# A change to a kernel

A Trainium2 kernel in raw Bass for eight cores. Each change is traced through the code before it is run; then its result is given, and at the end why.

## The inputs

From the reference program:

~~~python
kernel_name = 'mk_prb_d1_jaxref_1024_64761f'
def setup_inputs(seed: int = 0):
    np.random.seed(seed)
    _w = jnp.asarray
    def _L0_attn_setup():
        import jax, jax.numpy as jnp
        import numpy as np
        key = jax.random.key(seed)
        ks = jax.random.split(key, 5)
        B, T, D = (4, 4096, 1024)
        x = jax.random.normal(ks[0], (B, T, D), dtype=jnp.float32)
        Wqkv = jax.random.normal(ks[1], (D, 3 * D), dtype=jnp.float32) * D ** (-0.5)
        bqkv = jax.random.normal(ks[2], (3 * D,), dtype=jnp.float32) * 0.02
        Wout = jax.random.normal(ks[3], (D, D), dtype=jnp.float32) * D ** (-0.5)
        bout = jax.random.normal(ks[4], (D,), dtype=jnp.float32) * 0.02
        return {'x': x, 'Wqkv': Wqkv, 'bqkv': bqkv, 'Wout': Wout, 'bout': bout}
    _L0_attn_in = _L0_attn_setup()
    def _L0_ffn_setup():
        import jax, jax.numpy as jnp
        import numpy as np
        D_IN, D_HID = (1024, 4096)
        def _ternary(key, shape):
            return jax.random.randint(key, shape, -1, 2).astype(jnp.float32)
        def _tlin(x, w, s):
            return jnp.einsum('bsi,oi->bso', x, w) * s
        key = jax.random.key(seed)
        ks = jax.random.split(key, 12)
        inv = lambda fan: 1.0 / np.sqrt(fan).astype(np.float32)
        return {'x': jax.random.normal(ks[0], (4, 2048, D_IN), dtype=jnp.float32), 'w1_w': _ternary(ks[1], (D_HID, D_IN)), 'w1_s': jax.random.uniform(ks[2], (D_HID,), dtype=jnp.float32) * inv(D_IN), 'w2_w': _ternary(ks[3], (D_HID, D_IN)), 'w2_s': jax.random.uniform(ks[4], (D_HID,), dtype=jnp.float32) * inv(D_IN), 'h1_w': _ternary(ks[5], (D_HID, D_HID)), 'h1_s': jax.random.uniform(ks[6], (D_HID,), dtype=jnp.float32) * inv(D_HID), 'h2_w': _ternary(ks[7], (D_HID, D_HID)), 'h2_s': jax.random.uniform(ks[8], (D_HID,), dtype=jnp.float32) * inv(D_HID), 'w3_w': _ternary(ks[9], (D_IN, D_HID)), 'w3_s': jax.random.uniform(ks[10], (D_IN,), dtype=jnp.float32) * inv(D_HID)}
    _L0_ffn_in = _L0_ffn_setup()
    _d = {
        "L0_attn_x": _L0_attn_in["x"],
        "L0_attn_Wqkv": _L0_attn_in["Wqkv"],
        "L0_attn_bqkv": _L0_attn_in["bqkv"],
        "L0_attn_Wout": _L0_attn_in["Wout"],
        "L0_attn_bout": _L0_attn_in["bout"],
        "L0_ffn_w1_w": _L0_ffn_in["w1_w"],
        "L0_ffn_w1_s": _L0_ffn_in["w1_s"],
        "L0_ffn_w2_w": _L0_ffn_in["w2_w"],
        "L0_ffn_w2_s": _L0_ffn_in["w2_s"],
        "L0_ffn_h1_w": _L0_ffn_in["h1_w"],
        "L0_ffn_h1_s": _L0_ffn_in["h1_s"],
        "L0_ffn_h2_w": _L0_ffn_in["h2_w"],
        "L0_ffn_h2_s": _L0_ffn_in["h2_s"],
        "L0_ffn_w3_w": _L0_ffn_in["w3_w"],
        "L0_ffn_w3_s": _L0_ffn_in["w3_s"],
    }
    _x0 = _d["L0_attn_x"]
    _d["L0_attn_x"] = jax.random.normal(jax.random.fold_in(jax.random.key(seed), 1), (4, 4096, 1024), dtype=_x0.dtype)
    del _x0
    return _d
~~~

## The kernel

This version passes the check below. Parts that the changes do not touch are left out, as marked.

~~~python
import numpy as np
import ml_dtypes
import concourse.bass as bass
import concourse.mybir as mybir
from concourse.bass_utils import run_bass_kernel_spmd
from contextlib import ExitStack
F32 = mybir.dt.float32
BF16 = mybir.dt.bfloat16
F16 = mybir.dt.float16
AF = mybir.ActivationFunctionType
ALU = mybir.AluOpType
B, T, D, H = 4, 4096, 1024, 4096
NCORES = 8
TT = 1024
DC = D // 128
# ... lines 16 to 22 left out
MSCALE = 0.0625
# ... lines 24 to 28 left out
NG = 36
OPERAND = [
# ... lines 31 to 39 left out
class Ring:
    def __init__(self):
        self.items = []
        self.at = {}
    def add(self, key):
        self.at[key] = len(self.items)
# ... lines 46 to 65 left out
    place, before, last = {}, {}, {}
    def use(key, *banks):
        place[key] = banks
        before[key] = []
# ... lines 70 to 101 left out
def build_program():
# ... lines 103 to 116 left out
    out_h = nc.dram_tensor("out_fm", [D, T // 2], F32, kind="ExternalOutput").ap()
    part_h = nc.dram_tensor("part_fm", [D, T // 2], F32).ap()
    xn1_h = nc.dram_tensor("xn1", [128, DC * TT], F16).ap()
    RING = ring_order()
    PLACE, BEFORE = psum_order()
    with ExitStack() as ctx:
        en = ctx.enter_context
        cst = en(nc.sbuf_tensor("cst", [128, 168], F32))
# ... lines 125 to 129 left out
        tb = en(nc.sbuf_tensor("tb", [128, 512], F32))
        tu = en(nc.sbuf_tensor("tu", [128, 512], F32))
        ps = en(nc.psum_tensor("ps", [128, 4096], F32))
        BK, BV, BO, S1C, S2C, H1C, H2C, S3C = 8, 16, 24, 32, 64, 96, 128, 160
        def block(b, lo=0, n=8192):
            return blk[:, b * 8192 + lo:b * 8192 + lo + n]
        def chunk(b, c, n=1):
            return block(b, c * 512, n * 512)
        def f32_at(b, lo, n):
            return block(b, lo // 2, 2 * n).bitcast(F32)
        def at(lo, n):
            return blk[:, lo:lo + n]
        ones_b, ones_f, eye = ones_sb[:, 0:128].bitcast(BF16), ones_sb[:, 128:256], ones_sb[:, 256:384]
        xt = [at(g * ROWLEN, ROWLEN) for g in range(NCH)]
        xt_ones = at(0, NCH * ROWLEN).rearrange("p (g e) -> p g e", g=NCH)[:, :, D:ROWLEN]
        wk = [at(33024 + kc * 1024, 1024) for kc in range(DC)]
        xs = [at(lo, 2048).bitcast(F32) for lo in (33024, 35072, 37120, 39168, 51456, 53504, 65552, 67600)]
        xT = [at(lo, 1024) for lo in (45856, 46880, 47904, 48928, 69648, 70672)]
        kt = [at(57344 + u * 2052, 2052) for u in range(4)]
        mixed = [block(10, i * 1024, 1024) for i in range(DC)]
        mixed_bias, mix_buf = at(51456, 1024), [at(52480, 1024), at(53504, 1024)]
        unread = at(49952, 1026).bitcast(BF16)[:, 0:1025]
        kp = [at(51456 + j * 1024, 1024).bitcast(BF16) for j in range(3)]
        kp_odd = tu[:, :].bitcast(BF16)
        rq_b = at(54528, 2048).bitcast(F32)
        small = at(56576, 512).bitcast(F32)
        mv, rstd, nmr, nsq, root = (small[:, lo:lo + n] for lo, n in ((0, 64), (64, 32), (96, 32), (128, 32), (160, 32)))
        bn = [small[:, 192 + 12 * j:204 + 12 * j] for j in range(2)]
        rsum, bias_sq = small[:, 216:217], small[:, 217:218]
        rsum_h = at(57088, 2)[:, 0:1]
        mrow = {}
        lo = 41216
        for i in range(DC):
            mrow[i] = at(lo, row_width(i))
            lo += row_width(i) + 1
        pbuf = [[at(45856 + (2 * j + n) * 1024, 1024) for n in range(2)] for j in range(2)]
# ... lines 166 to 169 left out
        temps = {"a": (ta[:, :], tb[:, :], tu[:, :]),
                 "b": tuple(at(51456 + j * 1024, 1024).bitcast(F32) for j in range(3))}
        x_sums = [block(4), block(10)]
        pt = [f32_at(1, j * 2048, 512) for j in range(8)]
        ot = [f32_at(3, j * 2048, 512) for j in range(8)]
        def sil(t, q):
            lo = 6144 + (11, 12, 21, 22).index(q) * 512
            return x_sums[t][:, lo:lo + 512]
# ... lines 178 to 180 left out
            return x_sums[t][:, (n - 2) * 2048:(n - 1) * 2048].rearrange("p (c t) -> p c t", c=4)
        def rows(buf, c, n=TT):
            return buf[:, c * n:(c + 1) * n]
        def slot(pos, n=2048):
            return ring[:, (pos % NR) * 2048:(pos % NR) * 2048 + n]
        def area(key):
            banks = PLACE[key]
            return ps[:, banks[0] * 512:(banks[-1] + 1) * 512]
        def halves(key):
            return [ps[:, b * 512:(b + 1) * 512] for b in PLACE[key]]
# ... lines 191 to 196 stand in the diff
        s_x = [sem(f"s_x{j}") for j in range(NXS)]
        s_kt = [sem(f"s_kt{u}") for u in range(4)]
        s_wk = sem("s_wk")
        s_tp, s_G, s_ev, s_U, s_kq, s_bb = sem("s_tp"), sem("s_G"), sem("s_ev"), sem("s_U"), sem("s_kq"), sem("s_bb")
        s_form = sem("s_form")
        s_Bk, s_Bv, s_B, s_kb = sem("s_Bk"), sem("s_Bv"), sem("s_B"), sem("s_kb")
        s_fill = sem("s_fill")
        s_w = [sem(f"s_w{j}") for j in range(NR)]
        s_xo = [sem(f"s_xo{j}") for j in range(4)]
        s_po = [sem(f"s_po{j}") for j in range(4)]
        s_save = sem("s_save")
        s_load = sem("s_load")
        s_pt = [sem(f"s_pt{j}") for j in range(8)]
        s_ot = [sem(f"s_ot{j}") for j in range(8)]
        s_nrm, s_wo, s_row, s_Y, s_Z, s_kv = sem("s_nrm"), sem("s_wo"), sem("s_row"), sem("s_Y"), sem("s_Z"), sem("s_kv")
        s_mm = {kind: sem("s_mm_" + kind) for kind in ("k", "q")}
        s_W = {k: sem(f"s_W{k}") for k in range(1, 8)}
        s_first, s_u2, s_U3 = sem("s_first"), sem("s_u2"), sem("s_U3")
        s_d = {q: sem(f"s_d{q}") for q in (11, 12, 22)}
        s_sil = {q: sem(f"s_sil{q}") for q in (11, 12, 21, 22)}
        s_h = {q: sem(f"s_h{q}") for q in (11, 12, 21, 22)}
        s_ws, s_xT, s_wot = sem("s_ws"), sem("s_xT"), sem("s_wot")
        s_P = {k: sem(f"s_P{k}") for k in range(1, 8)}
        s_take, s_sqq, s_xt, s_mrow = sem("s_take"), sem("s_sqq"), sem("s_xt"), sem("s_mrow")
        s_vln, s_rstd, s_kln, s_root = sem("s_vln"), sem("s_rstd"), sem("s_kln"), sem("s_root")
        s_qln, s_rq = sem("s_qln"), sem("s_rq")
        s_a = sem("s_a")
# ... lines 224 to 229 stand in the diff
        s_T = {n: sem(f"s_T{n}") for n in range(1, 5)}
        s_b, s_u3, s_c22, s_c21, s_c12 = sem("s_b"), sem("s_u3"), sem("s_c22"), sem("s_c21"), sem("s_c12")
        s_y = {q: sem(f"s_y{q}") for q in (11, 12, 21, 22)}
        def own_tile(g):
            return xn_buf[g // 8 % 2].rearrange("p (c t) -> p c t", c=DC)[:, :, g % 8 * 128:(g % 8 + 1) * 128]
        def group_of(t, layer, j):
            return t * NG + LAYER_BASE[layer] + j
        def where(G):
            t, g = divmod(G, NG)
            layer = 0 if g < 16 else 1 if g < 32 else 2
            return t, layer, g - LAYER_BASE[layer]
        def result_count(G):
            t, layer, j = where(G)
            return t * 32 + LAYER_BASE[layer] + j + 1
        def y_count(G):
            t, layer, j = where(G)
            return t * 4 + j + 1
        def t_count(t, layer, q):
            return t * 12 + layer * 4 + q + 1
        def taken(key):
# ... lines 250 to 262 left out
            if kind == "Y" and n == 0:
                return s_p, KV_ORDER.index(0) + 1
            if kind in ("Y", "Z"):
                return s_py if kind == "Y" else s_pz, [j for j in KV_ORDER if j].index(n) + 1
            return s_diag, 1
        def unit_count(t, u):
            return t * 16 + u + 1
# ... lines 270 to 273 left out
        def ring_done(pos):
            kind, i, n = RING.items[pos]
# ... lines 276 to 283 left out
            if kind == "A11":
# ... lines 285 to 288 left out
        for pos, (kind, _, _) in enumerate(RING.items):
# ... lines 290 to 292 left out
        def landed(eng, key):
            pos = RING.at[key]
            eng.wait_ge(s_w[pos % NR], fills[pos])
            return slot(pos)
        def weight_source(kind, i, n):
# ... lines 298 to 303 left out
            quarter = ("A11", "A21", "A22", "A12").index(kind)
            layer, j = where(n)[1:]
            return (h1, h2, w3)[layer][j * 4 + quarter, :, :]
        def pool_program(po):
# ... lines 308 to 310 left out
            def load(key):
                pos = RING.at[key]
                po.dma_start(out=slot(pos), in_=weight_source(*key)).then_inc(s_w[pos % NR], 16)
            for pos, (kind, i, n) in enumerate(RING.items):
# ... lines 315 to 322 left out
                if (kind, i, n) == ("w1", 0, 0):
                    po.wait_ge(s_xt, NCH)
                    for u in range(4):
                        po.dma_start(out=at(33024 + u * 2048, 2048), in_=wqkv[4 + u, :, :]).then_inc(s_wk, 16)
# ... lines 327 to 330 left out
                if pos >= NR:
                    po.wait_ge(*ring_done(pos - NR))
                    if RING.items[pos - NR][0] == "S1":
                        po.wait_ge(s_S[2], ring_done(pos - NR)[1])
                load((kind, i, n))
        def out_rows(j, q):
            return j + (4 if q in (21, 22) else 0)
        Y = [(t, j, q) for t in range(2) for j in range(4) for q in (11, 22, 21, 12)]
        Y_AT = {key: n for n, key in enumerate(Y)}
        def y_place(t, j, q):
            r, col = out_rows(j, q), t * TT + (512 if q in (12, 22) else 0)
            return slice(r * 128, (r + 1) * 128), slice(col, col + 512)
        def sp_program(sp):
            def load_tokens(g):
                sp.dma_start(out=xs[g % NXS], in_=xt_hbm[g * 128:(g + 1) * 128, :]).then_inc(s_x[g % NXS], 16)
            for g in range(NXS):
                if g in (2, 3, 4):
                    sp.wait_ge(s_kt[g - 1], 16)
                load_tokens(g)
                if g == 0:
                    sp.dma_start(out=ones_sb[:, :], in_=ones_h).then_inc(s_one, 16)
            for g in range(NXS, NCH):
                sp.wait_ge(s_xt, g - NXS + 1)
                load_tokens(g)
                if g == 8:
                    sp.dma_start(out=cst[:, :], in_=consts).then_inc(s_ini, 16)
            sp.wait_ge(s_ev, 16)
            sp.dma_start(out=xn1_h, in_=xn_buf[1]).then_inc(s_save, 16)
            sp.wait_ge(s_save, 16)
            sp.wait_ge(s_mm["q"], 2 * DC)
            def load_x(n):
                t, c = divmod(n, DC)
                if n >= 4:
                    sp.wait_ge(s_po[n % 4], 16 * (n // 4))
                sp.dma_start(out=xo[n % 4], in_=x_hbm[c * 128:(c + 1) * 128, t * TT:(t + 1) * TT]
                             ).then_inc(s_xo[n % 4], 16)
            sp.wait_ge(s_kb, 1)
            for n in range(3):
                load_x(n)
            for n in range(2 * DC):
                t, c = divmod(n, DC)
                sp.wait_ge(s_add, n + 1)
                sp.dma_start(out=part_h[c * 128:(c + 1) * 128, t * TT:(t + 1) * TT], in_=xo[n % 4]
# ... lines 374 to 376 left out
            for j in range(4):
                sp.wait_ge(s_po[j], 64)
            def load_part(n):
                t, j, q = Y[n]
                r, col = y_place(t, j, q)
                sp.dma_start(out=pt[n % 8], in_=part_h[r, col]).then_inc(s_pt[n % 8], 16)
            for t in range(2):
                sp.wait_ge(s_P[7], group_of(t, 1, 15) + 1)
                if t == 0:
                    sp.wait_ge(s_P[2], group_of(0, 1, 15) + 1)
                    sp.dma_start(out=xn_buf[0], in_=xn1_h).then_inc(s_load, 16)
                for n in range(16 * t, 16 * t + 8):
                    load_part(n)
                for n in range(16 * t, 16 * t + 16):
# ... lines 391 to 401 stand in the diff
                    pe.wait_ge(*taken(old))
            def gram_step(i, e):
                out, width = area(("G", 0, i)), row_width(i)
                w = kt[e // 2][:, e % 2 * 1026:e % 2 * 1026 + 1025]
                for lo in range(0, width, 512):
                    hi = min(lo + 512, width)
                    m = pe.matmul(out[:, lo:hi], w[:, i * 128:(i + 1) * 128], w[:, i * 128 + lo:i * 128 + hi],
                                  start=(e == 0), stop=(e == DC - 1))
                if e == DC - 1:
                    m.then_inc(s_G, 1)
            def weights_gram():
# ... lines 413 to 422 left out
                for n, i in enumerate(FORMS[4:8]):
# ... lines 424 to 435 left out
            def key_form(g):
# ... lines 437 to 439 left out
                for i in range(DC):
# ... lines 441 to 446 left out
                    for b in range(3):
                        lo, hi = max(i * 128, b * 512), min((b + 1) * 512, D + 1)
                        if lo < hi:
                            m = pe.matmul(out[:, lo:hi], left, mrow[i][:, lo - i * 128:hi - i * 128],
# ... lines 451 to 453 left out
            def query(s, oc):
# ... lines 455 to 458 left out
                for kc in range(DC):
                    w = slot(RING.at[("q", 0, kc // 2)])
                    lo = kc % 2 * 1024 + oc * 128
# ... lines 462 to 498 left out
            def sums_of_column(j):
                for kind in ("Y", "Z") if j else ("Y",):
# ... lines 501 to 512 left out
                    m.then_inc(s_Y if kind == "Y" else s_Z, 1)
            def add_up(m):
                pe.wait_ge(s_p, m + 1)
                part = pbuf[m % 2][0]
# ... lines 517 to 539 left out
            def firsts(t, u):
                for w, kind in (("a", "w1"), ("b", "w2")):
                    landed(pe, (kind, t, u))
                    if u >= 2:
                        pe.wait_ge(s_sil[21] if w == "a" else s_h[21], unit_count(t, u - 2))
                    elif t == 0:
                        room(("chain", 0, u))
                    else:
                        last = group_of(0, 2, 3)
                        if u == 0:
                            pe.wait_ge(s_y[11], y_count(last))
                            pe.wait_ge(s_c21, last + 1)
                        else:
                            pe.wait_ge(s_c12, last + 1)
# ... lines 554 to 579 left out
            def fifths(t, u):
                if t == 0 and u == 0:
                    room(("fifth", 0, 0))
# ... lines 583 to 621 left out
            def attention_out(n, u):
                s, oc = divmod(n, DC)
                pe.wait_ge(s_wot, 64)
                w = wo_sb[oc // 2]
                if n == WO_TILES[u][0]:
                    pe.wait_ge(s_d[11], pair_count("b", 0, u - 1))
                else:
                    pe.wait_ge(s_add, n)
                for kc in range(DC):
                    if oc == 0:
                        pe.wait_ge(s_qk, s * DC + kc + 1)
                    for h in range(2):
                        m = pe.matmul(ps[:, (4 + h) * 512:(5 + h) * 512],
                                      w[:, kc * 256 + oc % 2 * 128:kc * 256 + (oc % 2 + 1) * 128],
# ... lines 636 to 644 stand in the diff
                            pe.wait_ge(s_g[quad], t * 32 + LAYER_BASE[layer - 1] + kc + 1)
                        else:
                            pe.wait_ge(s_h[quad], unit_count(t, kc))
                    if j == 0 and k >= 4 and kc % 4 == 0:
                        pe.wait_ge(s_T[{4: 4, 5: 1, 6: 2, 7: 3}[k]], t_count(t, layer, kc // 4))
# ... lines 650 to 662 stand in the diff
                g = G % NG
                if g == 0:
                    pe.wait_ge(s_sil[21], unit_count(t, 14))
                    pe.wait_ge(s_h[21], unit_count(t, 14))
                else:
                    if where(G - 1)[1] < 2:
                        pe.wait_ge(s_g[11], result_count(G - 1))
                    else:
                        pe.wait_ge(s_y[11], y_count(G - 1))
                w = landed(pe, ("A11", t, g))
                product(1, G, w, True)
                if g > 0:
                    finish(G - 1)
# ... lines 676 to 701 stand in the diff
                    transpose_chunk(g + 2)
                key_form(g)
            for s in range(2):
                for oc in range(DC):
                    query(s, oc)
                    if oc in (3, 5, 7):
                        norm_pair(s, oc // 2 - 1)
                    if (s, oc) == (1, 0):
                        norm_pair(0, 3)
            for n, i in enumerate(ROWS):
# ... lines 712 to 714 left out
            for v in range(4):
                landed(pe, ("v", 0, v))
            bias_part()
            for m, j in enumerate(KV_ORDER):
                sums_of_column(j)
                if m > 1:
                    add_up(m - 2)
            add_up(len(KV_ORDER) - 2)
            for t in range(2):
# ... lines 724 to 729 stand in the diff
                ac.wait_ge(s_ag, 2 * m + 2)
                ac.activation(r, mv[:, 4 * m + 1:4 * m + 4:2], AF.Ln, bias=f32(EPS)).then_inc(s_vln, 1)
                ac.wait_ge(s_vln, m + 1)
                ac.activation(r, r, AF.Exp, scale=f32(-0.5)).then_inc(s_rstd, 1)
            def normalise(g):
                ac.wait_ge(s_nmr, g // 2 + 1)
                ac.activation(xt[g][:, 0:D], xs[g % NXS], AF.Identity, bias=nmr[:, g:g + 1],
                              scale=rstd[:, g:g + 1]).then_inc(s_xt, 1)
            def take_form(i):
                ac.wait_ge(s_G, FORMS.index(i) + 1)
                src = area(("G", 0, i))
                ac.activation(mrow[i][:, 0:128], src[:, 0:128], AF.Identity)
                ac.activation(mrow[i][:, 128:row_width(i)], src[:, 128:row_width(i)], AF.Identity,
                              scale=f32(2.0)).then_inc(s_U, 1)
            def take_chunk(g):
                ac.wait_ge(s_tp, g + 1)
                src = area(("T", 0, g)).bitcast(F16).rearrange("p (c t) -> p c t", c=DC)
# ... lines 747 to 752 left out
                ac.activation(dst, src, AF.Identity).then_inc(s_ev, 1)
            def key_roots():
# ... lines 755 to 758 left out
                ac.activation(root, root, AF.Exp, scale=f32(-0.25)).then_inc(s_root, 1)
            def query_norm(s):
# ... lines 761 to 765 left out
                ac.activation(rq_b, rq_b, AF.Exp, scale=f32(-0.5)).then_inc(s_rq, 1)
            def take_q(s, oc):
# ... lines 768 to 771 left out
                ac.activation(dst, area(("q", s, oc)), AF.Identity, bias=cst[:, oc:oc + 1]).then_inc(s_take, 1)
# ... lines 773 to 779 left out
            def take_row(i):
                ac.wait_ge(s_row, ROWS.index(i) + 1)
                ac.activation(mrow[i], area(("row", 0, i))[:, 0:row_width(i)], AF.Identity,
                              scale=MSCALE).then_inc(s_mrow, 1)
# ... lines 784 to 786 left out
            def copy_first(w, t, u):
                ac.wait_ge(s_W[1], pair_count(w, t, u))
                if t + u:
                    ac.wait_ge(s_sil[11] if w == "a" else s_h[11], unit_count(t, u) - 1)
                ac.activation(temps[w][0], chain(w, t, u), AF.Identity).then_inc(s_first, 1)
            def copy_second(w, t, u):
                ac.wait_ge(s_W[6], pair_count(w, t, u))
                if t + u:
                    ac.wait_ge(s_sil[12] if w == "a" else s_h[12], unit_count(t, u) - 1)
                ac.activation(temps[w][1], chain(w, t, u), AF.Identity).then_inc(s_u2, 1)
            def copy_third(w, t, u):
                ac.wait_ge(s_W[7], pair_count(w, t, u))
                if t + u:
                    ac.wait_ge(s_sil[22] if w == "a" else s_h[22], unit_count(t, u) - 1)
                ac.activation(temps[w][2], chain(w, t, u), AF.Identity).then_inc(s_U3, 1)
            def silu(q, t, u):
                src = {11: temps["a"][0], 12: temps["a"][1], 22: temps["a"][2]}.get(q)
                if q == 21:
                    ac.wait_ge(s_W[4], pair_count("a", t, u))
                    src = chain("a", t, u)
                else:
                    ac.wait_ge(s_d[q], pair_count("a", t, u))
                if u:
                    ac.wait_ge(s_h[q], unit_count(t, u) - 1)
                elif t == 0:
                    ac.wait_ge(s_p, len(KV_ORDER))
                col = S1C + 2 * u + (1 if q in (21, 22) else 0)
                ac.activation(sil(t, q), src, AF.Silu, scale=cst[:, col:col + 1]).then_inc(s_sil[q], 1)
            def gate(t):
                if t == 1:
                    ac.wait_ge(s_y[21], 4)
                    ac.wait_ge(s_y[12], 4)
                    ac.wait_ge(s_y[22], 4)
                for u in range(17):
# ... lines 821 to 823 left out
                    else:
                        ac.wait_ge(s_P[1], t * NG + 1)
                        ac.activation(ta[:, :], bank(1, t * NG), AF.Identity).then_inc(s_a, 1)
# ... lines 827 to 836 left out
            def results(G, q, src, after):
                t, layer, j = where(G)
# ... lines 839 to 841 left out
                col = (H1C, H2C)[layer] + n
# ... lines 843 to 846 left out
                ac.activation(chunk(RESULT[layer][q], j), src, AF.Gelu,
                              scale=cst[:, col:col + 1]).then_inc(s_g[q], 1)
# ... lines 849 to 851 left out
            def group(G):
                t, layer, j = where(G)
# ... lines 854 to 856 left out
                if g > 0:
                    ac.wait_ge(s_P[1], G + 1)
                    if where(G - 1)[1] < 2:
                        ac.wait_ge(s_g[21], result_count(G - 1))
                    else:
                        ac.wait_ge(s_y[21], y_count(G - 1))
                    ac.activation(ta[:, :], bank(1, G), AF.Identity).then_inc(s_a, 1)
# ... lines 864 to 896 left out
        def dve_program(ve):
# ... lines 898 to 906 left out
            def shift(m):
                ve.wait_ge(s_rstd, m + 1)
                ve.scalar_tensor_tensor(nmr[:, 2 * m:2 * m + 2], mv[:, 4 * m:4 * m + 4:2], -1.0, rstd[:, 2 * m:2 * m + 2],
                                        ALU.mult, ALU.mult).then_inc(s_nmr, 1)
            def take_form(i):
                ve.wait_ge(s_G, FORMS.index(i) + 1)
                src = area(("G", 0, i))
                ve.tensor_copy(mrow[i][:, 0:128], src[:, 0:128])
                ve.tensor_scalar(mrow[i][:, 128:row_width(i)], src[:, 128:row_width(i)], 2.0, None,
                                 ALU.mult).then_inc(s_form, 1)
            def square_sum(g):
# ... lines 918 to 922 left out
                ve.scalar_tensor_tensor(unread, area(("U", 0, g))[:, 0:D + 1], 1.0, xt[g][:, 0:D + 1],
                                        ALU.mult, ALU.mult, accum_out=nsq[:, g:g + 1]).then_inc(s_kq, 1)
# ... lines 925 to 929 left out
            def scale_chunk(g):
                ve.wait_ge(s_root, 1)
                ve.tensor_scalar(xt[g], xt[g], root[:, g:g + 1], None, ALU.mult).then_inc(s_xr, 1)
            def norm_pair(s, j):
                J = s * 4 + j
                ve.wait_ge(s_sqq, 2 * J + 2)
                ve.tensor_tensor(kp[J % 3], kp[J % 3], kp_odd, ALU.add).then_inc(s_kp, 1)
# ... lines 937 to 939 left out
            def sum_of_roots():
                ve.wait_ge(s_root, 1)
                ve.scalar_tensor_tensor(nsq, root, MSCALE, root, ALU.mult, ALU.mult, accum_out=rsum).then_inc(s_rs, 1)
                ve.wait_ge(s_rs, 1)
                ve.tensor_copy(rsum_h, rsum).then_inc(s_rsh, 1)
            def mix_weights(i):
                bk, bv = bias[:, 0:1024], bias[:, 1024:2048]
                if i == DC:
                    ve.tensor_tensor(mixed_bias, bk, bv, ALU.mult).then_inc(s_B, 1)
# ... lines 949 to 957 left out
                ve.tensor_tensor(mix_buf[i % 2], wk[i], bv, ALU.mult).then_inc(s_Bk, 1)
                ve.tensor_tensor(mixed[i], slot(RING.at[("v", 0, i // 2)])[:, i % 2 * 1024:(i % 2 + 1) * 1024], bk,
                                 ALU.mult).then_inc(s_Bv, 1)
                ve.wait_ge(s_Bk, i + 1)
                ve.wait_ge(s_Bv, i + 1)
                ve.tensor_tensor(mixed[i], mixed[i], mix_buf[i % 2], ALU.add).then_inc(s_B, 1)
            def column_products(m):
# ... lines 965 to 972 left out
                if j == 0:
                    ve.tensor_tensor(a, y, left, ALU.mult).then_inc(s_p, 1)
                    return
                n = [i for i in KV_ORDER if i].index(j)
                ve.tensor_tensor(a, y, left, ALU.mult).then_inc(s_py, 1)
                ve.wait_ge(s_Z, n + 1)
                ve.tensor_tensor(b, z, right, ALU.mult).then_inc(s_pz, 1)
                ve.wait_ge(s_py, n + 1)
                ve.wait_ge(s_pz, n + 1)
                ve.tensor_tensor(a, a, b, ALU.add).then_inc(s_p, 1)
            def extract_kv():
                ve.wait_ge(s_kv, len(KV_ORDER))
                ve.wait_ge(s_qs, 2 * DC)
                ve.scalar_tensor_tensor(rq_b.rearrange("p (c t) -> p c t", c=DC),
                                        area(("kv", 0, 0)).rearrange("p (c t) -> p c t", c=DC), 1.0 / MSCALE,
                                        eye.unsqueeze(1).to_broadcast([128, DC, 128]),
                                        ALU.mult, ALU.mult).then_inc(s_diag, 1)
                ve.wait_ge(s_diag, 1)
                ve.tensor_reduce(kv_acc[:, :], rq_b.rearrange("p (c t) -> p c t", c=DC), mybir.AxisListType.X,
                                 ALU.add).then_inc(s_kvc, 1)
            def scale_by_kv(s, oc):
                ve.wait_ge(s_kvc, 1)
                ve.tensor_scalar(rows(qbuf[s], oc), rows(qbuf[s], oc), kv_acc[:, oc:oc + 1], None,
                                 ALU.mult).then_inc(s_qk, 1)
            def t_sum(n, t, layer, q):
                o = OPERAND[layer]
                count = t_count(t, layer, q)
                if n == 1:
                    out, a, b = o[5], o[5], o[1]
                elif n == 2:
                    ve.wait_ge(s_T[1], count)
                    out, a, b = o[6], o[3], o[5]
                elif n == 3:
                    ve.wait_ge(s_T[2], count)
                    out, a, b = o[7], o[6], o[1]
                else:
                    ve.wait_ge(s_T[2], count)
                    out, a, b = o[4], o[2], o[6]
                ve.tensor_tensor(chunk(out, 4 * q, 4), chunk(a, 4 * q, 4), chunk(b, 4 * q, 4),
                                 ALU.subtract).then_inc(s_T[n], 1)
# ... lines 1013 to 1015 left out
            def weight_sum(t, u, n):
                return slot(RING.at[("sw", t, u)])[:, (n - 1) * 1024:n * 1024].rearrange("p (k c o) -> p k c o", k=2, c=4)
            def unit_sums(t, u):
                landed(ve, ("w1", t, u))
                landed(ve, ("w2", t, u))
                ve.wait_ge(*ring_done(RING.at[("sw", t, u)] - NR))
                w = weight_pair(t, u)
                a11, a21, a22 = w[:, :, 0:4, 0:128], w[:, :, 0:4, 128:256], w[:, :, 4:8, 128:256]
                ve.tensor_tensor(weight_sum(t, u, 1), a21, a22, ALU.add).then_inc(s_ws, 1)
                ve.wait_ge(s_ws, sum_count(t, u, 1))
                ve.tensor_tensor(weight_sum(t, u, 2), weight_sum(t, u, 1), a11, ALU.subtract).then_inc(s_ws, 1)
                ve.tensor_tensor(a21, a11, a21, ALU.subtract).then_inc(s_ws, 1)
            def unit_last_sum(t, u):
# ... lines 1029 to 1032 left out
                ve.tensor_tensor(a12, a12, weight_sum(t, u, 2), ALU.subtract).then_inc(s_ws, 1)
            def input_sum(t, n):
                if n == 1:
                    ve.tensor_tensor(x_part(0, 1), x_part(0, 1), x_part(0, 0), ALU.subtract).then_inc(s_xT, 1)
                elif n == 2:
                    ve.wait_ge(s_xT, 4 * t + 1)
                    ve.tensor_tensor(x_sum(t, 2), x_part(4, 1), x_part(0, 1), ALU.subtract).then_inc(s_xT, 1)
                else:
                    ve.wait_ge(s_xT, 4 * t + 2)
                    a, b = (x_sum(t, 2), x_part(0, 0)) if n == 3 else (x_part(4, 0), x_sum(t, 2))
                    ve.tensor_tensor(x_sum(t, n), a, b, ALU.subtract).then_inc(s_xT, 1)
            def add_temp(w, q, t, u):
# ... lines 1045 to 1050 left out
                ve.tensor_tensor(tmp, ps[:, n * 512:(n + 1) * 512], tmp, ALU.add).then_inc(s_d[q], 1)
            def gate_quarter(q, t, u):
                if q == 21:
                    n = 2 * (u % 2) + 1
                    src = ps[:, n * 512:(n + 1) * 512]
                    ve.wait_ge(s_W[4], pair_count("b", t, u))
                else:
                    src = temps["b"][(11, 12, 22).index(q)]
                    ve.wait_ge(s_d[q], pair_count("b", t, u))
                ve.wait_ge(s_sil[q], unit_count(t, u))
                col = S2C + 2 * u + (1 if q in (21, 22) else 0)
                dst = OPERAND[0][{11: 1, 12: 5, 21: 2, 22: 3}[q]]
                ve.scalar_tensor_tensor(chunk(dst, u), src, cst[:, col:col + 1], sil(t, q),
                                        ALU.mult, ALU.mult).then_inc(s_h[q], 1)
            def h_sums(n, t, quarter):
                ve.wait_ge(s_h[12 if n == 1 else 22], unit_count(t, 4 * quarter + 3))
                t_sum(n, t, 0, quarter)
            def gate(t):
                for u in range(17):
                    tiles = WO_TILES[u] if t == 0 and u < 16 else []
# ... lines 1071 to 1076 stand in the diff
                        add_temp("a", 12, t, u - 1)
                        add_temp("b", 12, t, u - 1)
                        for n in tiles[1:2]:
                            attention_out(n)
                        gate_quarter(22, t, u - 1)
                        gate_quarter(12, t, u - 1)
                    if u < 16:
                        add_temp("a", 11, t, u)
                        add_temp("b", 11, t, u)
                        if t == 0 and u == 0:
                            extract_kv()
                        gate_quarter(11, t, u)
                        unit_last_sum(t, u)
                    if u < 15:
                        unit_sums(t, u + 1)
                    elif u == 15:
                        early_sums(t * NG)
                    if t == 0 and u < 2:
                        if u == 0:
                            input_sum(0, 4)
                        for oc in range(DC):
# ... lines 1098 to 1113 stand in the diff
                c = n % DC
                ve.scalar_tensor_tensor(xo[n % 4], ps[:, 2048:3072], cst[:, BO + c:BO + c + 1],
                                        xo[n % 4], ALU.add, ALU.add).then_inc(s_add, 1)
            def output(G, q, sum_ap, after):
                t, layer, j = where(G)
                if layer < 2:
                    return
                n = Y_AT[(t, j, q)]
                col = S3C + out_rows(j, q)
                ve.wait_ge(*after)
                ve.wait_ge(s_pt[n % 8], 16 * (n // 8 + 1))
                if n >= 8:
                    ve.wait_ge(s_ot[n % 8], 16 * (n // 8))
                ve.scalar_tensor_tensor(ot[n % 8], sum_ap, cst[:, col:col + 1], pt[n % 8],
                                        ALU.mult, ALU.add).then_inc(s_y[q], 1)
            def rest_22(G):
                ve.wait_ge(s_P[7], G + 1)
                if G % NG > 0:
                    prev = G - 1
                    if where(prev)[1] < 2:
                        ve.wait_ge(s_g[22], result_count(prev))
# ... lines 1135 to 1140 stand in the diff
            def rest_21_12(G):
# ... lines 1142 to 1150 stand in the diff
                a21 = landed(ve, ("A21", t, g))
                a22 = landed(ve, ("A22", t, g))
                ve.wait_ge(*ring_done(at["S1"] - NR))
                s1 = slot(at["S1"])
                ve.tensor_tensor(s1, a21, a22, ALU.add).then_inc(s_S[1], 1)
                a11 = landed(ve, ("A11", t, g))
                ve.wait_ge(s_S[1], G + 1)
                ve.tensor_tensor(a21, a11, a21, ALU.subtract).then_inc(s_S[3], 1)
            def group(G):
                t, layer, j = where(G)
                g = G % NG
# ... lines 1162 to 1180 stand in the diff
                    ve.wait_ge(s_g[22], result_count(G - 1) - 2)
                    for q in range(3):
                        t_sum(2, t, layer + 1, q)
                ve.wait_ge(s_P[6], G + 1)
                ve.wait_ge(s_a, G + 1)
                if g > 0:
                    if where(G - 1)[1] < 2:
                        ve.wait_ge(s_g[12], result_count(G - 1))
                    else:
# ... lines 1190 to 1195 stand in the diff
                    for q in range(2):
                        t_sum(4, t, layer, q)
                a12 = landed(ve, ("A12", t, g))
                ve.wait_ge(s_P[2], G + 1)
                ve.wait_ge(s_S[2], G + 1)
                ve.tensor_tensor(a12, a12, a11, ALU.subtract).then_inc(s_S[4], 1)
                output(G, 11, bank(1, G), (s_P[2], G + 1))
                if j == 0:
                    for q in range(2, 4):
                        t_sum(4, t, layer, q)
                if layer < 2 and j % 4 == 0 and j > 0:
# ... lines 1207 to 1221 stand in the diff
                measure(g)
                aggregate(g)
            shift(0)
            take_form(5)
            measure(2)
            measure(3)
            aggregate(2)
            aggregate(3)
            take_form(3)
# ... lines 1231 to 1247 left out
            for j in range(8):
                for g in range(4 * j, 4 * j + 4):
                    scale_chunk(g)
                norm_pair(*divmod(j, 4))
# ... lines 1252 to 1260 left out
            unit_sums(0, 0)
# ... lines 1262 to 1266 left out
            for t in range(2):
                gate(t)
                for g in range(NG):
                    group(t * NG + g)
# ... lines 1271 to 1327 left out
    for core in range(NCORES):
# ... lines 1329 to 1333 left out
    for core in range(NCORES):
# ... lines 1335 to 1338 left out
~~~

## The check

Each version is built for the chip and then run in the instruction-level simulator with its race detector on. The run must end, and the outputs must be finite and agree with the reference within bounds. A version can fail by a data race, a semaphore race, a deadlock, NaN or inf, wrong values, a read of memory that it has not written, or a refusal by the build. The simulator fills memory that was never written with NaN and refuses most reads of bytes that still belong to an earlier tile.

## Change 1, to the kernel above

~~~diff
--- before.py
+++ after.py
@@ -191,6 +191,7 @@
         def bank(k, G):
             n = {1: 0, 2: 0, 6: 1, 7: 1, 4: 1}.get(k, 2 + G % 2)
             return ps[:, n * 512:(n + 1) * 512]
+        last_banks = [ps[:, b * 512:b * 512 + 256] for b in (4, 5)]
         def sem(name):
             return en(nc.semaphore(name))
         s_ini, s_one = sem("s_ini"), sem("s_one")
@@ -224,6 +225,7 @@
         s_g = {q: sem(f"s_g{q}") for q in (11, 12, 21, 22)}
         s_bn, s_ag, s_nmr, s_xr, s_kp = (sem(n) for n in ("s_bn", "s_ag", "s_nmr", "s_xr", "s_kp"))
         s_rs, s_rsh, s_py, s_pz, s_p = sem("s_rs"), sem("s_rsh"), sem("s_py"), sem("s_pz"), sem("s_p")
+        s_fold = sem("s_fold")
         s_diag, s_kvc = sem("s_diag"), sem("s_kvc")
         s_qs, s_qk, s_add = sem("s_qs"), sem("s_qk"), sem("s_add")
         s_S = {n: sem(f"s_S{n}") for n in range(1, 5)}
@@ -391,11 +393,18 @@
                     _, j, q = Y[n]
                     r, col = y_place(t, j, q)
                     sp.wait_ge(s_y[q], t * 4 + j + 1)
+                    if n == len(Y) - 1:
+                        sp.dma_start(out=out_h[r, col.start:col.start + 256], in_=ot[n % 8][:, 0:256]
+                                     ).then_inc(s_ot[n % 8], 16)
+                        sp.wait_ge(s_y[q], t * 4 + j + 2)
+                        sp.dma_start(out=out_h[r, col.start + 256:col.stop], in_=ot[n % 8][:, 256:512]
+                                     ).then_inc(s_ot[n % 8], 16)
+                        continue
                     sp.dma_start(out=out_h[r, col], in_=ot[n % 8]).then_inc(s_ot[n % 8], 16)
                     if n + 8 < 16 * t + 16:
                         load_part(n + 8)
             for j in range(8):
-                sp.wait_ge(s_ot[j], 64)
+                sp.wait_ge(s_ot[j], 80 if j == (len(Y) - 1) % 8 else 64)
         def pe_program(pe):
             def room(key):
                 for old in BEFORE[key]:
@@ -636,9 +645,9 @@
                                       rows(qbuf[s], kc)[:, h * 512:(h + 1) * 512],
                                       start=(kc == 0), stop=(kc == DC - 1))
                 m.then_inc(s_wo, 1)
-            def product(k, G, w, first):
+            def product(k, G, w, first, part=range(16)):
                 t, layer, j = where(G)
-                for kc in range(16):
+                for kc in part:
                     if j == 0 and k in (1, 2, 3):
                         quad = {1: 11, 2: 21, 3: 22}[k]
                         if layer > 0:
@@ -650,13 +659,22 @@
                     m = pe.matmul(bank(k, G), w[:, kc * 128:(kc + 1) * 128], chunk(OPERAND[layer][k], kc),
                                   start=(first and kc == 0), stop=(kc == 15),
                                   skip_group_check=not first)
-                m.then_inc(s_P[k], 1)
+                if kc == 15:
+                    m.then_inc(s_P[k], 1)
             def finish(G):
                 t, _, g = G // NG, 0, G % NG
                 pe.wait_ge(s_u3, G + 1)
                 product(4, G, slot(RING.at[("A22", t, g)]), False)
                 pe.wait_ge(s_c22, G + 1)
                 pe.wait_ge(s_S[4], G + 1)
+                if G == 2 * NG - 1:
+                    w = slot(RING.at[("A12", t, g)])
+                    for out, lo in zip(last_banks, (0, 256)):
+                        for kc in range(16):
+                            m = pe.matmul(out, w[:, kc * 128:(kc + 1) * 128],
+                                          chunk(OPERAND[2][3], kc)[:, lo:lo + 256], start=(kc == 0), stop=(kc == 15))
+                        m.then_inc(s_P[3], 1)
+                    return
                 product(3, G, slot(RING.at[("A12", t, g)]), False)
             def group(G):
                 t, layer, j = where(G)
@@ -676,26 +694,45 @@
                 else:
                     fourths(t, 15)
                     thirds(t, 15)
-                    pe.wait_ge(s_a, G + 1)
-                    product(2, G, landed(pe, ("A12", t, g)), False)
-                    pe.wait_ge(s_sil[21], unit_count(t, 15))
-                    pe.wait_ge(s_h[21], unit_count(t, 15))
+                if g == NG - 1:
+                    sixth(G, w)
+                    second(G)
+                    seventh(G)
+                    fifth(G)
+                    return
+                if j == 0:
+                    second(G, range(0, 8))
+                    if g == 0:
+                        pe.wait_ge(s_sil[21], unit_count(t, 15))
+                        pe.wait_ge(s_h[21], unit_count(t, 15))
+                    fifth(G)
+                    sixth(G, w)
+                    second(G, range(8, 16))
+                else:
+                    fifth(G)
+                    sixth(G, w)
+                    second(G)
+                seventh(G)
+            def second(G, part=range(16)):
+                t, g = divmod(G, NG)
+                pe.wait_ge(s_a, G + 1)
+                product(2, G, landed(pe, ("A12", t, g)), False, part)
+            def fifth(G):
+                t, g = divmod(G, NG)
                 pe.wait_ge(s_S[1], G + 1)
                 if g > 1:
                     pe.wait_ge(s_c12, G - 1)
                 product(5, G, slot(RING.at[("S1", t, g)]), True)
+            def sixth(G, w):
                 pe.wait_ge(s_S[2], G + 1)
-                if g > 0:
+                if G % NG > 0:
                     pe.wait_ge(s_c21, G)
                 product(6, G, w, True)
-                if g > 0:
-                    pe.wait_ge(s_a, G + 1)
-                    product(2, G, landed(pe, ("A12", t, g)), False)
+            def seventh(G):
+                t, g = divmod(G, NG)
                 pe.wait_ge(s_b, G + 1)
                 pe.wait_ge(s_S[3], G + 1)
-                product(7, G, slot(RING.at[("A21", t, g)]), False)
-                if g == NG - 1:
-                    finish(G)
+                product(7, G, landed(pe, ("A21", t, g)), False)
             weights_gram()
             for g in range(NCH):
                 if g + 2 < NCH:
@@ -724,6 +761,7 @@
                 hidden1(t)
                 for g in range(NG):
                     group(t * NG + g)
+                finish(t * NG + NG - 1)
         def act_program(ac):
             def inverse_deviation(m):
                 r = rstd[:, 2 * m:2 * m + 2]
@@ -1071,6 +1109,13 @@
                     if u > 0:
                         add_temp("a", 22, t, u - 1)
                         add_temp("b", 22, t, u - 1)
+                        if t == 0 and u >= 14:
+                            h_sums(2, t, u - 14)
+                        if t == 1 and u in (5, 9, 13):
+                            if u == 5:
+                                for m in range(8):
+                                    ve.wait_ge(s_ot[m], 32)
+                            h_sums(2, t, u // 4 - 1)
                         for n in tiles[0:1]:
                             attention_out(n)
                         gate_quarter(21, t, u - 1)
@@ -1098,16 +1143,15 @@
                             scale_by_kv(u, oc)
                     if u in (4, 8, 12):
                         h_sums(1, t, u // 4 - 1)
-                        if t == 1:
-                            if u == 4:
-                                for m in range(8):
-                                    ve.wait_ge(s_ot[m], 32)
-                            h_sums(2, t, u // 4 - 1)
-                    if t == 0 and u in (14, 15):
-                        for quarter in ((0, 1), (2,))[u - 14]:
-                            h_sums(2, t, quarter)
                 h_sums(1, t, 3)
+                second_sum(t * NG)
                 h_sums(2, t, 3)
+            def second_sum(G):
+                t, g = divmod(G, NG)
+                s1, a11 = slot(RING.at[("S1", t, g)]), slot(RING.at[("A11", t, g)])
+                ve.wait_ge(s_P[1], G + 1)
+                ve.wait_ge(s_S[3], G + 1)
+                ve.tensor_tensor(a11, s1, a11, ALU.subtract).then_inc(s_S[2], 1)
             def attention_out(n):
                 ve.wait_ge(s_wo, n + 1)
                 ve.wait_ge(s_xo[n % 4], 16 * (n // 4 + 1))
@@ -1135,6 +1179,9 @@
                     else:
                         ve.wait_ge(s_y[22], y_count(prev))
                 ve.tensor_tensor(tu[:, :], bank(7, G), ta[:, :], ALU.add).then_inc(s_u3, 1)
+                if G == NG - 1:
+                    unit_sums(1, 0)
+                ve.wait_ge(s_P[5], G + 1)
                 ve.wait_ge(s_u3, G + 1)
                 ve.tensor_tensor(tu[:, :], bank(5, G), tu[:, :], ALU.add).then_inc(s_c22, 1)
                 output(G, 22, tu[:, :], (s_c22, G + 1))
@@ -1142,9 +1189,32 @@
                 ve.wait_ge(s_P[4], G + 1)
                 ve.tensor_tensor(ta[:, :], bank(4, G), ta[:, :], ALU.add).then_inc(s_c21, 1)
                 output(G, 21, ta[:, :], (s_c21, G + 1))
+                if G == 2 * NG - 1:
+                    last_output(G)
+                    return
                 ve.wait_ge(s_P[3], G + 1)
                 ve.tensor_tensor(tb[:, :], bank(3, G), tb[:, :], ALU.add).then_inc(s_c12, 1)
                 output(G, 12, tb[:, :], (s_c12, G + 1))
+            def fold_12(G):
+                t, _, j = where(G)
+                n = Y_AT[(t, j, 12)]
+                scale = cst[:, S3C + out_rows(j, 12):S3C + out_rows(j, 12) + 1]
+                ve.wait_ge(s_P[5], G + 1)
+                ve.wait_ge(s_b, G + 1)
+                ve.tensor_tensor(tb[:, :], bank(5, G), tb[:, :], ALU.add).then_inc(s_c12, 1)
+                ve.wait_ge(s_c12, G + 1)
+                ve.wait_ge(s_pt[n % 8], 16 * (n // 8 + 1))
+                ve.scalar_tensor_tensor(tb[:, :], tb[:, :], scale, pt[n % 8], ALU.mult, ALU.add).then_inc(s_fold, 1)
+            def last_output(G):
+                t, _, j = where(G)
+                n = Y_AT[(t, j, 12)]
+                scale = cst[:, S3C + out_rows(j, 12):S3C + out_rows(j, 12) + 1]
+                ve.wait_ge(s_fold, 1)
+                ve.wait_ge(s_ot[n % 8], 16 * (n // 8))
+                for i, (src, half) in enumerate(zip(last_banks, (slice(0, 256), slice(256, 512)))):
+                    ve.wait_ge(s_P[3], G + 1 + i)
+                    ve.scalar_tensor_tensor(ot[n % 8][:, half], src, scale, tb[:, half],
+                                            ALU.mult, ALU.add).then_inc(s_y[12], 1)
             def early_sums(G):
                 t, g = divmod(G, NG)
                 at = {part: RING.at[(part, t, g)] for part in ("S1", "A11", "A21", "A22")}
@@ -1162,19 +1232,16 @@
                 if g > 0:
                     rest_22(G - 1)
                     early_sums(G)
-                s1, a11 = slot(RING.at[("S1", t, g)]), slot(RING.at[("A11", t, g)])
-                ve.wait_ge(s_P[1], G + 1)
-                ve.wait_ge(s_S[3], G + 1)
-                ve.tensor_tensor(a11, s1, a11, ALU.subtract).then_inc(s_S[2], 1)
-                if g > 0:
+                    second_sum(G)
                     rest_21_12(G - 1)
+                a11 = slot(RING.at[("A11", t, g)])
                 if j == 0:
                     if layer > 0:
                         ve.wait_ge(s_g[12], result_count(G - 1))
                         t_sum(1, t, layer, 3)
                         t_sum(2, t, layer, 3)
                         ve.wait_ge(s_P[5], G)
-                    for q in range(4):
+                    for q in range(2):
                         t_sum(3, t, layer, q)
                 if layer < 2 and j == 15:
                     ve.wait_ge(s_P[1], G + 1)
@@ -1190,6 +1257,8 @@
                         ve.wait_ge(s_y[12], y_count(G - 1))
                 ve.tensor_tensor(tb[:, :], bank(6, G), ta[:, :], ALU.add).then_inc(s_b, 1)
                 if j == 0:
+                    for q in range(2, 4):
+                        t_sum(3, t, layer, q)
                     if layer > 0:
                         ve.wait_ge(s_P[6], G)
                         ve.wait_ge(s_g[21], result_count(G - 1))
@@ -1207,15 +1276,15 @@
                     ve.wait_ge(s_g[11], result_count(G - 1))
                     ve.wait_ge(s_g[12], result_count(G - 1))
                     t_sum(1, t, layer + 1, j // 4 - 1)
-                if t == 0 and g == NG - 2:
+                if t == 0 and g in (NG - 3, NG - 2):
                     ve.wait_ge(s_load, 16)
                     ve.wait_ge(s_P[3], group_of(0, 1, 15) + 1)
-                    for n in range(1, 5):
+                    for n in (1, 2) if g == NG - 3 else (3, 4):
                         input_sum(1, n)
                 if g == NG - 1:
-                    if t == 0:
-                        unit_sums(1, 0)
                     rest_22(G)
+                    if t == 1:
+                        fold_12(G)
                     rest_21_12(G)
             bias = slot(RING.at[("bias", 0, 0)])
             for g in range(2):
~~~

### Trace

1. The hunks, in order.
 - `last_banks`: 256-column views of PSUM banks 4 and 5.
 - `s_fold`: one more semaphore.
 - SP: the last output (n=31, key (1,3,12), slot 7) goes out as two DMAs, and the final wait on `s_ot[7]` becomes 80.
 - PE `product` gains `part`. `finish` gains a split last product into `last_banks`, with two increments of `s_P[3]`.
 - PE `group` is reordered: 5, 6, 2, 7 normally; half of 2, then 5, 6, rest of 2, 7 when j==0; 6, 2, 7, 5 when g==35. `finish` of the last group moves to the outer loop.
 - DVE `gate`: `h_sums(2, ...)` moves. `second_sum` for g==0 moves to the end of the gate.
 - DVE `rest_22` gains a wait on `s_P[5]`; `unit_sums(1, 0)` moves into it. `rest_21_12`, `fold_12` and `last_output` handle the last group.
 - DVE `group`: `t_sum(3)` is split, and `input_sum` is split over g=33 and g=34.

2. Banks. `bank(k, G)`: products 1 and 2 use bank 0; 6, 7 and 4 use bank 1; 5 and 3 use bank 2+G%2. G=71 gives bank 3 and G=70 gives bank 2. Banks 4 and 5 are used by `attention_out` (columns 2048:3072), which ended in t=0, and possibly by gate chains. `gate_quarter` reads n=2*(u%2)+1, that is banks 1 and 3, so the printed chains use 0 to 3. Whether fourths or fifths touch 4 and 5 is left out; by G=71 the gate is long past, and later PE writes follow in order. The `attention_out` reads were complete before the SP partial stores. Each half has its own bank, and `start` at kc==0 clears only that bank. While PE writes bank 5, DVE reads bank 4. No collision.

3. Product 2 accumulates on bank 0 after product 1, and `first` is False. Between them ACT copies bank 0 into `ta` (`s_a`), and product 2 waits `s_a >= G+1`. Does any other start into bank 0 intervene between the two halves? 5 goes to bank 2+G%2 and 6 to bank 1. No. The split issues kc 0..7 and then 8..15, and the increment comes only at kc==15. `start=(first and kc==0)` is False. Good.

4. Product 7 accumulates on bank 1 after 6, and product 4 after 7. In the new order 6, 2, 7 the DVE read of bank 1 for `s_b` waits `s_P[6]`; 7 waits `s_b`. DVE `rest_22` reads bank 1 after `s_P[7]`, and `finish` waits `s_u3` before product 4. Good. Product 6 of G+1 starts bank 1 after `s_c21 >= G+1`. For g>0 that wait stands as `pe.wait_ge(s_c21, G)`.

5. Bank 2+G%2: product 5(G) starts it, `rest_22` reads it (`s_c22`), and `finish` waits `s_c22` before product 3(G). Product 5(G) also waits `s_c12 >= G-1`, that is the read for G-2. For g in 0, 1 there is no such wait. For g==0, t=0, the bank was used by the gate; the chain reader of bank 3 is `gate_quarter(21)`, u=15, and `s_h[21]`, `s_sil[21]` for unit 15 are waited before `fifth` at g==0. At t=0, g=1, bank 3 is covered by the same waits. At G=36 (bank 2) and G=37 (bank 3) the gate of t=1 lies between, as before.

6. At g==0, the first half of `second` now precedes the `s_sil[21]`/`s_h[21]` waits; product 2 writes bank 0, which product 1 already holds. Operand `chunk(OPERAND[0][2], kc)` for product 2 carries waits on `s_h[21]` at `unit_count(t, kc)` per kc through the branch `k in (1, 2, 3)`. Product 6 to bank 1 comes after the u=15 waits, as `fifth` does. Good.

7. Operand order for j==0. Product 5 needs T1 (`s_T[1]`), product 6 needs T2, product 7 needs T3, product 4 needs T4. DVE at g==0: the gate ends `h_sums(1, t, 3)`, `second_sum`, `h_sums(2, t, 3)`. `second_sum(G)` waits `s_P[1] >= G+1`. Product 1 on PE needs h11 of all units, produced by `gate_quarter(11)` earlier in DVE order, and `s_sil[21]`/`s_h[21]` of unit 14 at the head of the group. ACT copies after `s_P[1]`. So PE reaches `product(1)` without later DVE work. `s_S[3]` comes from `early_sums`, issued at u==15, which needs A21, A22 and A11 landed and the S1 slot's old user done. Unchanged.
 PE then does fourths and thirds at unit 15, of which thirds needs the DVE `add_temp` calls for quadrant 22 of u=16. Those precede the end of the gate. Does `second_sum` before `h_sums(2, t, 3)` block? No, `s_P[1]` is issued before fourths.

8. `second_sum` rewrites a11 in place; product 1 (the reader of A11) is done by `s_P[1]`, and `early_sums` reads a11 for `s_S[3]`, waited. Product 6 uses w=A11 slot after `s_S[2]`. DVE `a12 - a11` later waits `s_S[2]`. At g==0, `group` now has `a11 = slot(...)` still defined. Good.

9. Deadlock at j==0, layer 0. DVE in `group`: `t_sum(3, q=0,1)`, then waits `s_P[6]` and `s_a`, then `s_b`, then `t_sum(3, q=2,3)`. PE product 6 needs S2, T2 and a first half of product 2 (A12 landed, h21). Product 7 needs `s_b` and `s_T[3]` counts up to 4, given after. Fine. T3 writes o[7] from o[6] and o[1]; which buffers alias is in the OPERAND lines left out. Product 4 operand T4 writes o[4] from o[2], o[6]; o[4] may alias.

10. Layer>0, j==0 (G=16). DVE: `rest_22(15)`, `early_sums(16)`, `second_sum(16)`, `rest_21_12(15)`, then waits `s_g[12] >= result_count(15)`, `t_sum(1, q=3)`, `t_sum(2, q=3)`, then `s_P[5] >= G`.
 `t_sum(2)` for q 0..2 is issued in a part that reads `for q in range(3): t_sum(2, t, layer + 1, q)` under j==15 with `s_g[22]`. But `t_sum(2, q=3)` reads chunk 15 of operand o[3], quadrant 22 results of G-1; the order of `s_g[22]` before it: `rest_22(15)` produces `s_c22`, then ACT. The visible diff does not alter this.
 Now PE order for G=16: product 1(16), `finish(15)`, half of product 2, 5, 6, rest. DVE must give `s_c12(15)` from `rest_21_12(15)`, which waits `s_P[4]`, `s_P[3]` in `finish(15)`. `finish(15)` waits `s_u3`, `s_c22`, `s_S[4]`: from `rest_22(15)` and group 15. Good. `second_sum(16)` waits `s_P[1] >= 17`; product 1(16) has per-kc waits on `s_g[11]` up to kc=15, result of G=15 quadrant 11, after `s_P[2] >= 16`. Product 2(15) precedes. Good.

11. Half of product 2 at G=16 reads `chunk(OPERAND[1][2], 0..7)` with `s_g[21]` waits to kc+1, results of groups 0..7: available. The rest waits results of group 15 quadrant 21, after `s_c21(15)`: DVE `rest_21_12(15)`, ahead of `t_sum`. ACT gelu for 21 of group 15 sits in left-out ACT code; ACT must not wait for something PE does after `second`. ACT `group(G)` waits `s_P[1] >= G+1` and `s_g[21] >= result_count(G-1)` before the `ta` copy, so results 21 of G-1 precede `s_a(G)`. Consistent.

12. Does T3's second half, issued after product 6 is complete, overwrite something being read? In old order all T3 preceded product 6. The old code waits `s_P[5] >= G` before T3 (product 5 of G-1, the previous layer's reader of a buffer), and `s_P[6] >= G`, `s_g[21]` after for T4. Running T3 later only adds completed readers, but writers into o[6]/o[1] matter. T3 reads o[1], operand 1 of this layer; results of group G in this layer go to the RESULT buffers, and ACT might write quadrant results of G into a buffer holding o[1]... That cannot occur for group j=0 chunk 0 while products still need all of o[1]. Fine.

13. The ta/tb/tu life. `rest_22` reads `ta` (ACT copy plus?) : `tu = bank7 + ta`; `tb = bank6 + ta`. Is `ta` meant to be U2 in both? `s_b`: tb = 6+ta. `s_u3`: bank 1 now holds 6+7, so tu = 6+7+ta. Then `rest_21_12`: `ta = bank4 + ta`, and `tb = bank3 + tb`, where old bank 5/3 accumulated. Check: `finish` product 3 uses `first=False`, thus accumulates onto product 5: bank = 5+3, so c12 = 6+ta+5+3. In the last group, `fold_12` does tb = bank5 + tb, with `s_P[5] >= 72`, `s_b >= 72`; then tb = tb*scale + pt; then `last_output` gives ot = src*scale + tb. Equal algebraically. Good.

14. `fold_12` runs after `rest_22(G)`, before `rest_21_12`. It writes `tb` with in-place read of `pt[7]`, whose loading `load_part(31)` occurs after SP finished n=23 and the `s_pt[7]` count 16*(31//8+1)=64 matches four loads. `output` for n=31 is not called in the last group. `s_fold` is waited at 1 before `last_output`. `s_c12 >= 72` incremented once in `fold_12`. The second `scalar_tensor_tensor` waits `s_c12 >= G+1`. `rest_22`'s `output(22)` reads `tu`, untouched.

15. `s_P[3]`: for G=71, increments 72 and 73; waits G+1+i are 72, 73. `s_y[12]`: SP waits t*4+j+1 = 8 and then 9; increments of 12 are 7 before plus 2. Slot 7 order: (n%4==3) is q=12, so `ot[7]` and `ot[3]` are quadrant 12; slot 7 is used by n=7, 15, 23, 31: three DMAs (48) before n=31. `last_output` waits `s_ot[7] >= 48`. The final sum is 48+32=80; `(len(Y)-1)%8` is 7. Good. Two DMAs in flight on one semaphore, with nobody waiting for an intermediate value: the first waiter is 80, the total. DMA 1 reads columns 0:256 while DVE writes 256:512: disjoint. The `continue` skips `load_part` only for n=31, where n+8=39 is not under 32. Good.

16. DVE gate t=1 h_sums(2): the wait `s_ot[m] >= 32` moves to u==5; are slots m of count 32 enough? t=0 wrote two per slot. T2 output o[6] may cover the `ot` area in block 3; still waited. T2 was at u=4, 8, 12 after T1; now at u=5, 9, 13, after `add_temp`. It needs `s_h[22]` of unit 4*quarter+3: at u=5, unit 3's `gate_quarter(22)` ran at u=4. Good. For t=0, u=14, 15, 16 do quarters 0, 1, 2. Quarter 2 at u=16 needs h22 of unit 11. The loop `range(17)` reaches 16. T1 of quarter 2 occurred at u=12. Then quarter 3 at the end. Was the old t=0 delay to 14 for `attention_out`/pt regions? `WO_TILES` u<16 finishes by then; the new place is at u=14 before `attention_out` of tiles[0:1], where the old place was at the end of u=14. Does `OPERAND[0][6]` alias anything (qbuf, xo) live until u=14? Old quarters 0, 1 came after the place of the u=14 attention tiles, quarter 2 after that of u=15. New quarter 0 comes before the place of the tiles of u=14, after PE's tiles of u≤13 by DVE order. Buffers are in lines left out (OPERAND, `qbuf`, WO_TILES). PE `attention_out` reads `qbuf` and `wo_sb`. The printed lines show no collision; this is the unclosed place.

17. `unit_sums(1, 0)` now sits in `rest_22` under `G == NG - 1`, with G=35 only. It needs w1/w2 (1,0) landed and `ring_done` of the `sw` slot's predecessor. The ring order places t=1 entries after those of group 35; the pool load waits `ring_done(pos-NR)`. Predecessors may be group 35's slots: A11 done at `s_S[4]`, S1 at `s_P[5]`, A12 at `s_P[3]`, A22 at `s_P[4]`. Old: it ran before `rest_22(35)`, when PE had done 5, 6, 2, 7 but not `finish(35)`, so those predecessors cannot have needed products 3, 4 of 35. New: `s_u3` is already issued. PE at g==35 does 6, 2, 7, 5: `s_P[5]` needs `s_S[1]` and `s_c12 >= 34`, both earlier. No DVE work after `unit_sums` is needed by 5. Good.

18. Now `ring_done` for S1: pool adds `wait_ge(s_S[2], ring_done(pos-NR)[1])` for an S1 predecessor. With 5 last at g==35, S2 is earlier. For normal groups S1 is read by PE 5 and DVE `second_sum`; both waited. A11's reuse is at product 6 presumably, and DVE's `a12 - a11` also reads A11, before `s_S[4]`. If `ring_done` for A11 names `s_S[4]` or `s_P[6]` is left out (lines 285 to 288). DVE's S4 waits `s_P[2]`. With old order at g>0 also 5, 6, 2; so unchanged, except at g==0 and g==35, where 2 still follows 6.

19. A12 at g==0: formerly 2 came before 5, 6; now as elsewhere. A21's `landed` in `seventh` adds a true wait only.

20. `input_sum` at g=33: n=1 writes `x_part(0,1)` in place, n=2 writes `x_sum(1,2)`. `x_sums[1]` is block 10. Waits: `s_load`, `s_P[3] >= group_of(0,1,15)+1`. In layer 2, are blocks of `x_sums[1]` or xn_buf[0] live at g=33? SP loads xn_buf[0] after products 7 and 2 of layer 1's last group. Block 10 is presumably a layer 1 buffer, as the same wait served g=34, and products of layer 2 read through G=35 either way, so the g=33 place sees no different set of readers after layer 1. `s_xT` thresholds 4t+1, 4t+2 keep order. n=1 reads x_part(0,0), and n=3 waits 4t+2. Good.

21. g==35 PE path: j=3 in layer 2. 6 waits `s_c21 >= 35`, 2, 7, then 5 waits `s_c12 >= G-1`. DVE group: `rest_22(34)`, `second_sum`, `rest_21_12(34)`, `s_b`, S4 (waits P2), `output(11)`, then `rest_22(35)` waits P7 → `s_u3`, then P5 → `s_c22`. The added `s_P[5]` wait is what the new order needs. For normal groups P5 precedes P7. `finish(35)` then waits `s_u3`, `s_c22`, `s_S[4]`. No cycle. For G=71, last product 3 operand `OPERAND[2][3]` is whole since layer 2 began. `fold_12` reads bank 3 while PE writes bank 1 (product 4): no collision. `rest_21_12` reads bank 1 after `s_P[4]`, while PE writes 4.

22. `finish(35)` at t=0 moved to the outer loop: same PE position, after `fifth`. Next `firsts(1, 0)` waits `s_y[11]` and `s_c21`, `s_c12`, as before.

23. Weighing. The new orders each carry a wait, counts agree, and banks 4 and 5 are idle at the end. The riskiest new access is the split product into `last_banks` with folded partials; `ve.wait_ge(s_P[3], G + 1 + i)` closes it. The residual doubt is the earlier `h_sums(2)` at t=0 against left-out aliases. The forecast is a pass.

Verdict before the run: it passes the check (chance of passing: 77 in 100).

### Result

The version passed the check. It also gave the right result on a Trainium2 chip.

## Why change 1 passed

A near version failed with a data race:

~~~text
PsumBankConflict: PSUM bank conflict (core 0): DVE READ(ps) and the earlier PE WRITE(ps) both use PSUM bank 3, partitions 0-31, and nothing orders them: the earlier instruction is PE instruction #12018 and engine DVE is only synchronized with PE instructions through #12002.
Prior Instruction I-14927 :  PE Matmult out=[dt.float32@ps_set+1792:[[4096, 128], [1, 256]]] in=[dt.float16@blk_set+57088:[[90112, 128], [1, 256]], dt.float16@ring_set+12160:[[18432, 128], [1, 128]]] start_tensor_calc=False stop_tensor_calc=True tile_size=(128, 128) tile_position=(0, 0)  update:S[s_P3]++1
[cut]
~~~

From that version to this one (the hunks that bear on the fault; 2 others are left out):

~~~diff
--- before.py
+++ after.py
@@ -192,4 +192,5 @@
             n = {1: 0, 2: 0, 6: 1, 7: 1, 4: 1}.get(k, 2 + G % 2)
             return ps[:, n * 512:(n + 1) * 512]
+        last_banks = [ps[:, b * 512:b * 512 + 256] for b in (4, 5)]
         def sem(name):
             return en(nc.semaphore(name))
@@ -655,6 +657,5 @@
                     if j == 0 and k >= 4 and kc % 4 == 0:
                         pe.wait_ge(s_T[{4: 4, 5: 1, 6: 2, 7: 3}[k]], t_count(t, layer, kc // 4))
-                    m = pe.matmul(bank(k, G)[:, half], w[:, kc * 128:(kc + 1) * 128],
-                                  chunk(OPERAND[layer][k], kc)[:, half],
+                    m = pe.matmul(bank(k, G), w[:, kc * 128:(kc + 1) * 128], chunk(OPERAND[layer][k], kc),
                                   start=(first and kc == 0), stop=(kc == 15),
                                   skip_group_check=not first)
@@ -668,6 +669,10 @@
                 pe.wait_ge(s_S[4], G + 1)
                 if G == 2 * NG - 1:
-                    for half in (slice(0, 256), slice(256, 512)):
-                        product(3, G, slot(RING.at[("A12", t, g)]), False, half=half)
+                    w = slot(RING.at[("A12", t, g)])
+                    for out, lo in zip(last_banks, (0, 256)):
+                        for kc in range(16):
+                            m = pe.matmul(out, w[:, kc * 128:(kc + 1) * 128],
+                                          chunk(OPERAND[2][3], kc)[:, lo:lo + 256], start=(kc == 0), stop=(kc == 15))
+                        m.then_inc(s_P[3], 1)
                     return
                 product(3, G, slot(RING.at[("A12", t, g)]), False)
@@ -1191,16 +1196,23 @@
                 ve.tensor_tensor(tb[:, :], bank(3, G), tb[:, :], ALU.add).then_inc(s_c12, 1)
                 output(G, 12, tb[:, :], (s_c12, G + 1))
+            def fold_12(G):
+                t, _, j = where(G)
+                n = Y_AT[(t, j, 12)]
+                scale = cst[:, S3C + out_rows(j, 12):S3C + out_rows(j, 12) + 1]
+                ve.wait_ge(s_P[5], G + 1)
+                ve.wait_ge(s_b, G + 1)
+                ve.tensor_tensor(tb[:, :], bank(5, G), tb[:, :], ALU.add).then_inc(s_c12, 1)
+                ve.wait_ge(s_c12, G + 1)
+                ve.wait_ge(s_pt[n % 8], 16 * (n // 8 + 1))
+                ve.scalar_tensor_tensor(tb[:, :], tb[:, :], scale, pt[n % 8], ALU.mult, ALU.add).then_inc(s_fold, 1)
             def last_output(G):
                 t, _, j = where(G)
                 n = Y_AT[(t, j, 12)]
                 scale = cst[:, S3C + out_rows(j, 12):S3C + out_rows(j, 12) + 1]
-                ve.wait_ge(s_b, G + 1)
-                ve.wait_ge(s_pt[n % 8], 16 * (n // 8 + 1))
-                ve.scalar_tensor_tensor(tb[:, :], tb[:, :], scale, pt[n % 8], ALU.mult, ALU.add).then_inc(s_c12, 1)
-                ve.wait_ge(s_c12, G + 1)
+                ve.wait_ge(s_fold, 1)
                 ve.wait_ge(s_ot[n % 8], 16 * (n // 8))
-                for i, half in enumerate((slice(0, 256), slice(256, 512))):
+                for i, (src, half) in enumerate(zip(last_banks, (slice(0, 256), slice(256, 512)))):
                     ve.wait_ge(s_P[3], G + 1 + i)
-                    ve.scalar_tensor_tensor(ot[n % 8][:, half], bank(3, G)[:, half], scale, tb[:, half],
+                    ve.scalar_tensor_tensor(ot[n % 8][:, half], src, scale, tb[:, half],
                                             ALU.mult, ALU.add).then_inc(s_y[12], 1)
             def early_sums(G):
@@ -1272,4 +1284,6 @@
                 if g == NG - 1:
                     rest_22(G)
+                    if t == 1:
+                        fold_12(G)
                     rest_21_12(G)
             bias = slot(RING.at[("bias", 0, 0)])
~~~

The place that could most easily break is the last group's quadrant 12. Its product 3 is split so that DVE can finish the first 256 columns while PE computes the second 256.

The near version kept both halves in `bank(3, G)`, which is bank 3 for G=71. The message names its write at `ps_set+1792`, that is 3·512+256: the second half, PE #12018. DVE was synchronised only through #12002, 16 PE instructions earlier, which is likely the first half's last matmul. DVE's read is likely `bank(3, G)[:, half]` for columns 0 to 255, released by `ve.wait_ge(s_P[3], G + 1 + i)` with i=0. The columns are disjoint, yet the bank is the same.

The deciding rule comes from the Trainium skill's PSUM page, and the message agrees: guard PSUM by bank and quadrant, not by address. The page says disjoint columns of one bank still collide.

`last_banks` keeps this version right: the halves go to banks 4 and 5, so DVE reads bank 4 while PE writes bank 5. Each half starts afresh with `start=(kc == 0)`, so product 5, left in bank 3, has to be added separately. `fold_12` does that after `s_P[5]`, and `last_output` waits `s_fold`. In the kernel before the change, one whole product 3 preceded the read.

The trace in hindsight. The forecast was right. Step 2 decided it: separate banks for the halves, "while PE writes bank 5, DVE reads bank 4". Step 13 showed the folded sum is equal, and step 15's 72/73, 8/9 and 80 recount correctly.

Step 22 is false: "`firsts(1, 0)` waits `s_y[11]` and `s_c21`, `s_c12`". For u=0 it waits only the first two; `s_c12` is in the `else`, for u=1.

Step 18 is false: "unchanged, except at g==0 and g==35". At g=16 and g=32 (j==0) half of product 2 now also precedes 5 and 6. Its "2 still follows 6" is wrong at g=0 as well: before the change the whole of 2 came ahead of 6 there, and after it the first half still does. For the same reason step 19's "now as elsewhere" is false: at g=0 the first half of 2 still precedes 5 and 6, unlike in a group with j above 0.

Step 12's "In old order all T3 preceded product 6" is false. Only DVE's own wait on `s_P[6]` came after all of T3; on PE, product 6 waits `s_S[2]`, `s_c21` and T2, never T3.

Step 23 says that `ve.wait_ge(s_P[3], G + 1 + i)` closes the split product. That wait alone does not: the near version had the same line and failed, and the separate banks are what it lacked.

Steps 2, 9, 12, 16, 18 and 20 rested partly on left-out lines or guesses. The pass settles step 16's open doubt for the checker, and the chip result was also right.

To carry over. When a PSUM result is split by columns so that one engine reads the first part while PE still writes the second, check that the parts lie in different banks, since disjoint columns of one bank still conflict. Then check that any partial sum left in the old bank is added exactly once.
